# Macaron block: top-2 experts, causal linear attention, top-2 experts again

A Trainium2 kernel in raw Bass, and a series of changes to it. Each change is traced through the code, then its result is given.

The kernel handles 8192 tokens in 16 groups of 512 and runs a mixture-of-experts layer twice (`ffn[0]` 0 and 1), with linear attention fused into the second pass through `streams_of`. In each pass Activation and DVE, joined by Pool in the second, normalise tokens into `row` slots as high and low fp16 halves, PE computes logits, positions and the shared expert, and Pool scatters the rows to `routed` by indirect DMA. A second phase then takes 72 blocks of 256 rows: SP loads them into `xe`, PE applies the block's expert, and Pool scatters the results to `result`. Each engine has its own instruction stream, ordered by counting semaphores such as `s_placed_rows`, `s_scattered` and `s_block_T`. `phase_end` brings the five engines together between phases.

## The inputs

The reference program's inputs, by name, type and shape:

~~~text
L0_attn_x: float32 [32, 256, 128]
L0_attn_W_attn: float32 [128, 384]
L0_attn_b_attn: float32 [384]
L0_attn_W_proj: float32 [128, 128]
L0_attn_b_proj: float32 [128]
L0_ffn_gate_w: float32 [128, 8]
L0_ffn_Wg: float32 [8, 128, 352]
L0_ffn_Wu: float32 [8, 128, 352]
L0_ffn_Wd: float32 [8, 352, 128]
L0_ffn_Sg: float32 [128, 176]
L0_ffn_Su: float32 [128, 176]
L0_ffn_Sd: float32 [176, 128]
~~~

## The kernel

This version passes the check below. Parts that the changes do not touch are left out, as marked.

~~~python
import math
from contextlib import ExitStack
import concourse.bass as bass
from concourse import mybir
F32, F16, I32, U32 = mybir.dt.float32, mybir.dt.float16, mybir.dt.int32, mybir.dt.uint32
ALU = mybir.AluOpType
ACT = mybir.ActivationFunctionType
AX = mybir.AxisListType
P = 128
D = 128
E = 8
K = 2
FI = 352
FS = 176
B, S = 32, 256
T = B * S
TILE = P
NJ = 4
GT = NJ * TILE
NG = T // GT
HEADS, HD = 16, 8
BLK = 256
HALVES = BLK // P
NBLK = T * K // BLK + E
NC = 3
FP = NC * P
SC = 2
UNITS = SC
SW = FS // SC
REGION = T + BLK
ROWS = E * REGION + E * BLK
WORDS = 130
NOTOK = float(1 << 20)
SX, SWT, SH, SY, SBIAS = 10, 8, 2, 4, 10
SF = SX + SWT
ONE_ROW = 32
EPS_LN, EPS_DEN = 1e-5, 1e-6
VD = HD + 1
KVW = HEADS * HD * VD
PHASES = 5
LAST = 4
XE = 4
ROWS_AHEAD = 4
def macaron(nc, x, w_attn, b_attn, w_proj, b_proj, gate_w, wg, wu, wd, sg, su, sd, out):
    ctx = ExitStack()
    with ctx:
        def sb(name, shape, dt=F32):
            return ctx.enter_context(nc.sbuf_tensor(name, shape, dt))
        def ps(name, shape, dt=F32):
            return ctx.enter_context(nc.psum_tensor(name, shape, dt))
        def sem(name):
            return ctx.enter_context(nc.semaphore(name))
        routed = nc.dram_tensor("routed_rows", (ROWS, WORDS), F32).ap()
        result = nc.dram_tensor("expert_results", (K * T, D), F32).ap()
        X = sb("X", [P, T // P * D])
        PR = sb("PR", [P, NG * NJ * K])
        WGU = sb("WGU", [P, 2, 2 * E * FP], F16)
        WG, WU = WGU[:, :, 0:E * FP], WGU[:, :, E * FP:2 * E * FP]
        WD = sb("WD", [P, 2, E * NC * D], F16)
        GW = sb("GW", [P, 2, E], F16)
        SGW = sb("SGW", [P, 2, FS], F16)
        SUW = sb("SUW", [P, 2, FS], F16)
        SDW = sb("SDW", [P, 2, SC * D], F16)
        AW = sb("AW", [P, 2, 3 * D], F16)
        PW = sb("PW", [P, 2, D], F16)
        WSIZE = E * NC * D
# ... lines 67 to 104 left out
        lg = sb("lg", [P, NJ, E])
        top = sb("top", [P, NJ, E])
        which = sb("which", [P, NJ, E], U32)
        margin = sb("margin", [P, NJ])
        pick = sb("pick", [P, K, NJ, E])
        chosen = sb("chosen", [P, NJ, E], F16)
        posb = sb("posb", [P, NJ, E])
        pk = sb("pk", [P, K, NJ, E])
        th = sb("th", [P, NJ])
        idx = [sb(f"idx{v}", [P, K, NJ], U32) for v in range(ROWS_AHEAD)]
        ssil = sb("ssil", [SW, SC, GT])
        sh32 = sb("sh32", [SW, SC, GT])
        shT = sb("shT", [SW, 2, SC, GT], F16)
# ... lines 118 to 136 left out
        Y = [reused("p (j k d) -> p j k d", j=NJ, k=K, d=D) for u in range(2)]
        YL = [space[:, u * K * GT:(u + 1) * K * GT].rearrange("p (j k d) -> p j k d", j=NJ, k=K) for u in range(LAST)]
# ... lines 139 to 150 left out
        PSUM = ps("PSUM", [P, 8 * 512])
        def bank(n, m=1):
            return PSUM[:, 512 * n:512 * (n + m)]
        PT = bank(0).bitcast(F16)
        PL = bank(1)
        PG = [bank(2), bank(3)]
        PS = [[(bank(2), bank(4)), (bank(3), bank(5))], [(bank(2), bank(3)), (bank(2), bank(3))]]
        HIDDEN = [bank(4, 2)[0:SW, :].rearrange("p (c t) -> p c t", c=SC), sh32[:, :, :]]
        PQKV = bank(2, 2).rearrange("p (a c) -> p a c", a=2)
        PT32 = bank(0)
        PXN = bank(7).rearrange("p (j d) -> p j d", j=NJ)
        POS = [bank(6), bank(4)]
        KV0 = (3 * 512 - KVW) // 2
        PKV = bank(5, 3)[:, KV0:KV0 + KVW]
        PE_T = bank(7).bitcast(F16)
        PE_Y = bank(6)
# ... lines 167 to 171 left out
        s_logits, s_chosen, s_positions, s_placed_rows = sem("s_logits"), sem("s_chosen"), sem("s_positions"), sem("s_placed_rows")
        s_margin, s_tanh = sem("s_margin"), sem("s_tanh")
        s_shared_gates, s_shared_ups, s_shared_silu, s_shared_hidden, s_shared_high, s_shared_low, s_shared_out, s_shared_added = (
            sem("s_shared_gates"), sem("s_shared_ups"), sem("s_shared_silu"), sem("s_shared_hidden"), sem("s_shared_high"), sem("s_shared_low"), sem("s_shared_out"), sem("s_shared_added"))
        s_scattered = [sem(f"s_scattered{v}") for v in range(ROWS_AHEAD)]
        s_row_words, s_second_tokens = sem("s_row_words"), sem("s_second_tokens")
        s_row_ends, s_padded = sem("s_row_ends"), sem("s_padded")
        s_block_rows = [sem(f"s_block_rows{v}") for v in range(XE)]
        s_block_turned, s_block_T, s_block_products, s_block_silu, s_block_hidden, s_block_high, s_block_low, s_block_out, s_block_results, s_block_places = (
            sem("s_block_turned"), sem("s_block_T"), sem("s_block_products"), sem("s_block_silu"), sem("s_block_hidden"), sem("s_block_high"), sem("s_block_low"),
            sem("s_block_out"), sem("s_block_results"), sem("s_block_places"))
        s_carrier = sem("s_carrier")
        s_ticket = sem("s_ticket")
# ... lines 185 to 193 left out
        s_stored = sem("s_stored")
        def wait(eng, s, v):
            if not isinstance(v, int) or v > 0:
                eng.wait_ge(s, v)
        def phase_end(eng, n):
            eng.drain().then_inc(s_phase, 1)
            eng.wait_ge(s_phase, PHASES * n)
        def pairs(eng, first, last, step, tail=2, head=2):
            for n in range(first, first + head):
                step(n, n % 2)
            with eng.Fori(0, (last - first - head - tail) // 2) as i:
                step(i * 2 + (first + head), 0)
                step(i * 2 + (first + head + 1), 1)
            for n in range(last - tail, last):
                step(n, n % 2)
        def fours(eng, first, last, step):
            for n in range(first, first + XE):
                step(n, n % XE)
            with eng.Fori(0, (last - first - 2 * XE) // XE) as i:
                for v in range(XE):
                    step(i * XE + (first + XE + v), v)
            for n in range(last - XE, last):
                step(n, n % XE)
# ... lines 217 to 224 left out
        def streams_of(eng, step):
            step(-2, 0, False, False, True, False)
            step(-1, 1, False, True, True, False)
            step(0, 0, True, True, True, False)
            with eng.Fori(0, (NG - 4) // 2) as i:
                step(i * 2 + 1, 1, True, True, True, True)
                step(i * 2 + 2, 0, True, True, True, True)
            step(NG - 3, 1, True, True, True, True)
            step(NG - 2, 0, True, True, False, True)
            step(NG - 1, 1, True, False, False, True)
            step(NG, 0, False, False, False, True)
        def known(g):
            return 2 if g < 2 else 4 if g < 4 else 8 + (g - 4) // 4 * 4
        def weight_parts(w, b):
            if not isinstance(w, int) or w < 2:
                src = space[:, bass.ds(w * WSIZE + b * 2 * FI, 2 * FI)].rearrange("p (e i) -> p e i", e=2)
                return [([WGU[:, a, bass.ds(w * (E * FP) + b * 2 * FP, 2 * FP)].rearrange("p (e i) -> p e i", e=2)[:, :, 0:FI]
                          for a in range(2)], src)]
            v, e, q = expert_w[2].rearrange("p (e c h) -> p e c h", e=E, c=NC), slice(2 * b, 2 * b + 2), FI - 2 * P
            d = [WD[:, a, :].rearrange("p (e c h) -> p e c h", e=E, c=NC) for a in range(2)]
            return [([x[:, e, 0:NC - 1, :] for x in d], v[:, e, 0:NC - 1, :]), ([x[0:q, e, NC - 1, :] for x in d], v[0:q, e, NC - 1, :])]
        def cols(n, width, at=0, size=None):
            return bass.ds(n * width + at, width if size is None else size)
        def X3(n):
            return X[:, cols(n, GT)].rearrange("p (j d) -> p j d", j=NJ)
        block = ctx.enter_context(nc.Block())
        @block.sync
        def _(sp):
            def tokens(ap, g):
                return ap[g * GT:(g + 1) * GT, :].rearrange("(j p) d -> p j d", p=P)
# ... lines 255 to 279 left out
            def pads(f):
                wait(sp, s_row_ends, f + 1)
                ends = nc.values_load_multi_w_load_instructions(base_i[0:1, :], engines=[sp.engine], min_val=0,
                                                                max_val=(E - 1) * REGION + T,
                                                                skip_runtime_bounds_check_because="counts of tokens")[1]
                for at in ends:
                    sp.dma_start(routed[bass.ds(at, BLK), :].rearrange("(h p) w -> p h w", p=P),
                                 pad_rows[:, :, :]).then_inc(s_padded, 16)
                sp.wait_ge(s_padded, 16 * (E * (f + 2)))
            def load_block(f):
                def step(n, v):
                    m = n - f * NBLK
                    wait(sp, s_block_T, n - (XE - 1))
                    wait(sp, s_block_places, n - (XE - 1))
                    at = sp.value_load(row_i[0:1, bass.ds(m, 1)], min_val=0, max_val=ROWS - BLK)
                    sp.dma_start(xe[v][:, :, :], routed[bass.ds(at, BLK), :].rearrange("(h p) w -> p h w", p=P)
                                 ).then_inc(s_block_rows[v], 16)
                return step
            def results(g, h):
                return result[bass.ds(g * (GT * K) + h * (GT * K // 2), GT * K // 2), :].rearrange("(j p k) d -> p j k d", p=P, k=K)
            def load_results(g, u):
                wait(sp, s_combined, g - 1)
                for h in range(2):
                    sp.dma_start(Y[u][:, 2 * h:2 * h + 2, :, :], results(g, h)).then_inc(s_Y[u], 16)
# ... lines 304 to 306 left out
            sp.wait_ge(s_filled, 1)
            for e in range(E):
                sp.dma_start(routed[E * REGION + e * BLK:E * REGION + (e + 1) * BLK, :].rearrange("(h p) w -> p h w", p=P),
                             pad_rows[:, :, :]).then_inc(s_padded, 16)
            for f in range(2):
                pads(f)
                phase_end(sp, 2 * f + 1)
                fours(sp, f * NBLK, (f + 1) * NBLK, load_block(f))
                phase_end(sp, 2 * f + 2)
                if f == 0:
                    pairs(sp, 0, NG, load_results)
            def store(g):
                sp.wait_ge(s_combined, g + (NG + 1))
                sp.dma_start(out[bass.ds(g * GT, GT), :].rearrange("(j p) d -> p j d", p=P), X3(g)).then_inc(s_stored, 16)
            for u in range(LAST):
                load_last(u, u)
# ... lines 323 to 330 left out
        def _(pool):
# ... lines 332 to 364 left out
            for v in range(ROWS_AHEAD):
                pool.iota(row[v][:, :, WORDS - 2], [[K * TILE, NJ]], base=(v if v < 2 else v - ROWS_AHEAD) * K * GT, channel_multiplier=K,
                          allow_small_or_imprecise_dtypes=True)
            pool.drain().then_inc(s_constants, 1)
            def scatter(n, u):
                pool.wait_ge(s_placed_rows, n + 1)
                pool.wait_ge(s_row_words, n + 1)
                pool.tensor_tensor(ticket[:, u:u + 1], ones32[:, 0:1], ones32[:, 0:1], ALU.mult).then_inc(s_ticket, 1)
                for k in range(K):
                    for j in range(NJ):
                        pool.indirect_dma_start(routed, bass.IndirectOffsetOnAxis(ap=idx[u][:, k, j:j + 1], axis=0),
                                                row[u][:, j, :], None).then_inc(s_scattered[u], 16)
            def results(n, u):
                pool.wait_ge(s_block_results, n + 1)
                pool.tensor_tensor(carrier[:, u:u + 1], ones32[:, 0:1], ones32[:, 0:1], ALU.mult).then_inc(s_carrier, 1)
                for h in range(HALVES):
                    pool.indirect_dma_start(result, bass.IndirectOffsetOnAxis(ap=eidx[u][:, h:h + 1], axis=0),
                                            ey[u][:, h, :], None, bounds_check=K * T - 1, oob_is_err=False
                                            ).then_inc(s_results[u], 16)
            def low(n, dst, slot, high, s_high, s_low):
                pool.wait_ge(s_high, n + 1)
                pool.tensor_tensor(dst, xn[:, slot, :, :], high, ALU.subtract).then_inc(s_low, 1)
            def outer(m, q, a):
                pool.wait_ge(s_features, m * 2 + (q + 1))
                k4 = qk[:, q, a, D:2 * D].rearrange("p (h j i) -> p h j i", h=HEADS, j=1).to_broadcast([P, HEADS, VD, HD])
                v4 = val[:, q, a, :, :].rearrange("p h (j i) -> p h j i", i=1).to_broadcast([P, HEADS, VD, HD])
                pool.tensor_tensor(kv[:, q, a, :].rearrange("p (h j i) -> p h j i", h=HEADS, j=VD), k4, v4, ALU.mult
                                   ).then_inc(s_outer, 1)
            def combine(g, u):
                pool.wait_ge(s_weighed, g - 1)
                for k in range(K):
                    pool.tensor_tensor(X3(g), X3(g), Y[u][:, :, k, :], ALU.add)
                    last = pool.drain()
                last.then_inc(s_combined, 1)
            def row_low(n, u):
                low(n, row[u][:, :, D // 2:D].bitcast(F16), 0, row[u][:, :, 0:D // 2].bitcast(F16), s_norm_high, s_norm_low)
            for f in range(2):
                ffn[0] = f
                if f == 0:
                    fours(pool, 0, NG, scatter)
                else:
                    def step(m, u, route, attend, ready, settle):
                        if attend:
                            outer(m + 1, 1, 0)
                        if ready:
                            low(m + 2, xa[:, 1, :, :], 1, xa[:, 0, :, :], s_attn_high, s_attn_low)
                        if attend:
                            outer(m + 1, 1, 1)
                        if ready and not (isinstance(m, int) and m in (-2, NG - 3)):
                            combine(m + 3, 1 - u)
                        if route:
                            row_low(m + NG, u)
                        if ready:
                            outer(m + 2, 0, 0)
                            outer(m + 2, 0, 1)
                        if settle:
                            scatter(m + (NG - 1), 1 - u)
                    for q in range(2):
                        pool.memset(val[:, q, :, :, HD:VD], 1.0)
                    streams_of(pool, step)
                for v in range(ROWS_AHEAD):
                    pool.wait_ge(s_scattered[v], 16 * K * NJ * (NG // ROWS_AHEAD + (NG // 2 if f and v < 2 else 0)))
                phase_end(pool, 2 * f + 1)
                pairs(pool, f * NBLK, (f + 1) * NBLK, results)
                for u in range(2):
                    pool.wait_ge(s_results[u], 16 * HALVES * NBLK // 2 * (f + 1))
                phase_end(pool, 2 * f + 2)
        @block.scalar
        def _(act):
# ... lines 434 to 450 left out
            def norm_first(g, v, known):
                act.wait_ge(s_deviations, known)
                wait(act, s_norm_low, g)
                normalize(PXN, v, g)
            def high_first(g, v):
                wait(act, s_scattered[v], (g - v) * (16 * K * NJ // ROWS_AHEAD))
                act.activation(row[v][:, :, 0:D // 2].bitcast(F16), PXN, ACT.Copy).then_inc(s_norm_high, 1)
            def norm(n, u, g):
                act.wait_ge(s_deviations, g + (NG + 3))
                normalize(xn[:, 0, :, :], 0, g)
            def high(n, u, g):
                act.wait_ge(s_scattered[u], (g - u) * (16 * K * NJ // 2) + 16 * K * NJ * NG // ROWS_AHEAD)
                act.activation(row[u][:, :, 0:D // 2].bitcast(F16), xn[:, 0, :, :], ACT.Copy).then_inc(s_norm_high, 1)
            def evacuate(n, u):
                act.wait_ge(s_norm_turned, n + 1)
                act.activation(xT[u][:, :, :], PT[:, :].rearrange("p (a t) -> p a t", a=2), ACT.Copy).then_inc(s_xT, 1)
            def shared_silu(n, c):
                act.wait_ge(s_shared_gates, n * UNITS + (c + 1))
                act.activation(ssil[:, c, :], PS[ffn[0]][c][0][0:SW, :], ACT.Silu,
                               scale=2.0 ** -(SX + SWT)).then_inc(s_shared_silu, 1)
            def shared_high(n):
                act.wait_ge(s_shared_hidden, n * UNITS + UNITS)
                wait(act, s_shared_out, n)
                act.activation(shT[:, 0, :, :], HIDDEN[ffn[0]], ACT.Copy).then_inc(s_shared_high, 1)
            def tanh(n):
                act.wait_ge(s_margin, n + 1)
                act.activation(th[:, :], margin[:, :], ACT.Tanh, scale=0.5 * 2.0 ** -(SX + SWT)).then_inc(s_tanh, 1)
            def words(n, v, g):
                tanh(n)
# ... lines 480 to 485 left out
                for k in range(K):
                    last = act.activation(pr[:, :, k], th[:, :], ACT.Copy, scale=0.5 - k, bias=0.5)
                last.then_inc(s_row_words, 1)
            def norm_high(m):
                act.wait_ge(s_deviations, m + (NG + 1))
                normalize(xn[:, 1, :, :], 1, m)
                act.activation(xa[:, 0, :, :], xn[:, 1, :, :], ACT.Copy).then_inc(s_attn_high, 1)
# ... lines 493 to 537 left out
                def step(n, u):
                    silu(n, u)
                    hi(n - 1, 1 - u)
                    results(n - 2, u)
# ... lines 542 to 552 left out
            def first_ffn(n, v, i=None, b=None):
                u = v % 2
                edge = isinstance(n, int)
                if not edge or n < NG - 1:
                    evacuate(n + 1, 1 - u)
                shared_silu(n, 0)
                words(n, v, n)
                shared_silu(n, 1)
                if edge and n == 0:
                    norm_first(2, 2, 4)
                if not edge or n < NG - 2:
                    high_first(n + 2, (v + 2) % 4)
                shared_high(n)
                if not edge or n < NG - 3:
                    norm_first(n + 3, (v + 3) % 4, known(n + 3) if edge else i * 4 + (8 if b < 3 else 12))
                if not edge:
                    expert_weights(i, b)
                elif 10 <= n < 14:
                    expert_weights(2, n - 10)
# ... lines 572 to 626 left out
        def _(pe):
# ... lines 628 to 645 left out
            def logits(n, u):
                pe.wait_ge(s_xT, n + 1)
                if ffn[0] == 0:
                    wait(pe, s_placed_rows, n)
                for j in range(NJ):
                    t = slice(j * P, (j + 1) * P)
                    for a in range(2):
                        mm = pe.matmul(PL[:, j * 2 * E:(j + 1) * 2 * E], xT[u][:, a, t], GW[:, :, :], start=(a == 0), stop=(a == 1))
                mm.then_inc(s_logits, 1)
            def gate_up(n, u, c):
                gates, ups = PS[ffn[0]][c]
                w = slice(c * SW, (c + 1) * SW)
                xh = [xT[u][:, a, :] for a in range(2)]
                if ffn[0] == 0:
                    wait(pe, s_shared_low, n)
                elif c == 1:
                    pe.wait_ge(s_shared_silu, n * UNITS + 1)
                product(gates[0:SW, :], [SGW[:, 0, w], SGW[:, 1, w]], xh).then_inc(s_shared_gates, 1)
                if ffn[0] == 1 and c == 1:
                    pe.wait_ge(s_shared_hidden, n * UNITS + 1)
                product(ups[0:SW, :], [SUW[:, 0, w], SUW[:, 1, w]], xh).then_inc(s_shared_ups, 1)
# ... lines 667 to 688 left out
            def attention_transposes(m):
                pe.wait_ge(s_attn_low, m + 1)
                if not isinstance(m, int) or m > 1:
                    pe.wait_ge(s_yaT, m - 1)
                else:
                    wait(pe, s_xaT, m)
                transpose_group(lambda part, j: xa[:, part, j, :], s_attn_turned)
            def qkv_products(m, q, a):
                j = 2 * q + a
                if q == 0:
# ... lines 699 to 701 left out
                    else:
                        wait(pe, s_qkv_parts, m * 2)
                        wait(pe, s_features, m * 2)
                else:
                    pe.wait_ge(s_qkv_parts, m * 2 + 1)
# ... lines 707 to 709 left out
                product(PG[a][:, 0:3 * D], [xaT[:, 0, t], xaT[:, 1, t]], [AW[:, 0, :], AW[:, 1, :]], start=False
                        ).then_inc(s_qkv_products, 1)
            def running_sums(m, q, a):
                j = 2 * q + a
                pe.wait_ge(s_outer, m * NJ + (j + 1))
                wait(pe, s_sums_read, m * NJ + j)
                for lo, hi in ((0, 512 - KV0), (512 - KV0, 1024 - KV0), (1024 - KV0, KVW)):
                    mm = pe.matmul(PKV[:, lo:hi], upto[:, :], kv[:, q, a, lo:hi], start=True, stop=(a == 0))
                    if a:
                        mm = pe.matmul(PKV[:, lo:hi], ones32[:, :], kv[:, q, 0, lo:hi], start=False, stop=True)
                mm.then_inc(s_running_sums, 1)
            def y_transposes(m, route):
                pe.wait_ge(s_y, m + 1)
                if route:
                    pe.wait_ge(s_xT, m + NG)
                else:
                    pe.wait_ge(s_xaT, m + 2)
                for j in range(NJ):
                    mm = pe.transpose(PT32[:, j * P:(j + 1) * P], y32[:, j, :], ident32[:, :])
                mm.then_inc(s_y_turned, 1)
            def project(m):
                pe.wait_ge(s_yaT, m + 1)
                if not isinstance(m, int) or m > 1:
                    pe.wait_ge(s_shared_added, m + (NG - 1))
                pe.matmul(POS[1], rows_p[:, :], bias[:, 3 * D:4 * D].rearrange("p (j d) -> p j d", j=1).to_broadcast([P, NJ, D]),
                          start=True, stop=False)
                for j in range(NJ):
                    t = slice(j * P, (j + 1) * P)
                    mm = product(POS[ffn[0]][:, j * D:(j + 1) * D], [yaT[:, 0, t], yaT[:, 1, t]], [PW[:, 0, :], PW[:, 1, :]],
                                 start=False, stop=(j == NJ - 1))
                mm.then_inc(s_projected, 1)
            def block_transposes(n, v):
                pe.wait_ge(s_block_rows[v], (n - v) * (16 // XE) + 16)
                wait(pe, s_block_T, n)
                for part in range(2):
                    for h in range(HALVES):
                        at = part * BLK + h * P
                        mm = pe.transpose(PE_T[:, at:at + P],
                                          xe[v][:, h, part * D // 2:(part + 1) * D // 2].bitcast(F16), ident[:, :])
                mm.then_inc(s_block_turned, 1)
            numbers = [pe.alloc_register(f"number{b}") for b in range(XE + 2)]
            def experts_now():
                return [pe.snap(r, min_val=0, max_val=E - 1) for r in numbers]
            def block_gate_up(n, u, e):
                pe.wait_ge(s_block_T, n + 1)
                wait(pe, s_block_hidden, n - 1)
                for W, o in ((WG, 0), (WU, NC * BLK)):
                    for c in range(NC):
                        w = [W[:, a, bass.ds(e * FP + c * P, P)] for a in range(2)]
                        at = 1536 * u + o + c * BLK
                        mm = product(PSUM[:, at:at + BLK], w, [eT[u][:, 0, :], eT[u][:, 1, :]])
                mm.then_inc(s_block_products, 1)
            def block_down(n, u, e):
                pe.wait_ge(s_block_low, n + 1)
                wait(pe, s_block_results, n)
                for h in range(HALVES):
                    t = slice(h * P, (h + 1) * P)
                    for c in range(NC):
                        w = [WD[:, a, bass.ds(e * (NC * D) + c * D, D)] for a in range(2)]
                        mm = product(PE_Y[:, h * D:(h + 1) * D], [ehT[u][:, 0, c, t], ehT[u][:, 1, c, t]], w,
                                     start=(c == 0), stop=(c == NC - 1))
                mm.then_inc(s_block_out, 1)
            def experts(f):
                n0, n1 = f * NBLK, (f + 1) * NBLK
                def step(n, v, e, e_down=None, ahead=True, load=None):
                    u = v % 2
                    if ahead:
                        block_transposes(n + 1, (v + 1) % XE)
                    block_gate_up(n, u, e)
                    if load is not None:
                        pe.reg_load(numbers, exp_i[0:1, bass.ds(load, XE + 2)])
                    if e_down is not None:
                        block_down(n - 2, u, e_down)
                pe.reg_load(numbers, exp_i[0:1, 0:XE + 2])
                e = experts_now()
                block_transposes(n0, 0)
                step(n0, 0, e[0])
                step(n0 + 1, 1, e[1])
                with pe.Fori(0, (NBLK - 4) // XE) as i:
                    e = experts_now()
                    for b in range(XE):
                        step(i * XE + (n0 + 2 + b), (2 + b) % XE, e[b + 2], e[b], load=i * XE + XE if b == XE - 1 else None)
                e = experts_now()
                step(n1 - 2, 2, e[2], e[0])
                step(n1 - 1, 3, e[3], e[1], ahead=False)
                block_down(n1 - 2, 0, e[2])
                block_down(n1 - 1, 1, e[3])
            def keep_warm(count):
                for _ in range(count):
                    pe.matmul(bank(0), ident[:, :], AW[:, :, :].rearrange("p a n -> p (a n)")[:, 0:512], start=True, stop=True)
            pe.wait_ge(s_constants, 1)
            pe.wait_ge(s_weights_low, 2)
            def first_ffn(n, v, i=None, b=None):
                u = v % 2
                edge = isinstance(n, int)
                logits(n, u)
                if not edge or n < NG - 1:
                    transposes(n + 1, (v + 1) % 4)
                gate_up(n, u, 0)
                positions(n)
                gate_up(n, u, 1)
                if not edge or n > 0:
                    down(n - 1)
                if not edge or n < NG - 1:
                    pe.wait_ge(s_xT, n + 2)
                    keep_warm(4)
            def streams(m, u, route, attend, ready, settle):
# ... lines 817 to 821 left out
                    else:
                        pe.wait_ge(s_qkv_parts, (m + 1) * 2 + 2)
                        pe.wait_ge(s_features, (m + 1) * 2 + 2)
                    gate_up(n - 1, 1 - u, 0)
                if attend:
                    running_sums(m + 1, 0, 1)
                    keep_warm(6)
                if settle:
                    gate_up(n - 1, 1 - u, 1)
                if attend:
                    running_sums(m + 1, 1, 0)
                if ready:
                    attention_transposes(m + 2)
# ... lines 835 to 847 left out
                    else:
                        down(n - 1, m)
                if route:
                    if settle:
                        pe.wait_ge(s_placed_rows, n)
                    logits(n, u)
                if attend:
                    y_transposes(m + 1, route)
                if ready:
                    running_sums(m + 2, 0, 0)
                if attend:
                    project(m + 1)
                if route:
                    positions(n)
            ffn[0] = 0
            transposes(0, 0)
# ... lines 864 to 874 left out
        def _(dve):
            def low(dst, src, high, scale):
                return dve.scalar_tensor_tensor(out=dst, in0=src, scalar=float(2 ** scale), in1=high,
                                                op0=ALU.mult, op1=ALU.subtract)
# ... lines 879 to 888 left out
            def moments(slot, g):
                xs = X3(g)
                for j in range(NJ):
                    dve.bn_stats(stats[:, slot, j, :], xs[:, j, :])
                dve.drain()
                for j in range(NJ):
                    dve.bn_aggr(mv[:, slot, j, :], stats[:, slot, j, :])
            def deviations(count, first=0, last=2):
                q = slice(first, last)
                v, y, a = var[:, q, :], rstd[:, q, :], newton[:, q, :]
                dve.drain()
                dve.tensor_scalar(v, mv[:, q, :, 1], EPS_LN, 2.0 ** (-2 * SX), ALU.add, ALU.mult)
                dve.drain()
                dve.tensor_scalar(y.bitcast(I32), v.bitcast(I32), -0.5, float(0x5f3759df), ALU.mult, ALU.add)
                dve.drain()
                for _ in range(3):
                    dve.tensor_tensor(a, y, y, ALU.mult)
                    dve.drain()
                    dve.scalar_tensor_tensor(out=a, in0=a, scalar=-0.5, in1=v, op0=ALU.mult, op1=ALU.mult)
                    dve.drain()
                    dve.scalar_tensor_tensor(out=y, in0=a, scalar=1.5, in1=y, op0=ALU.add, op1=ALU.mult)
                    dve.drain()
                dve.scalar_tensor_tensor(out=shift[:, q, :], in0=mv[:, q, :, 0], scalar=-1.0, in1=y, op0=ALU.mult,
                                         op1=ALU.mult).then_inc(s_deviations, count)
            def choose(n, u, g):
                wait(dve, s_row_words, n)
                dve.wait_ge(s_logits, n + 1)
                dve.tensor_reduce(lg[:, :, :], PL[:, 0:NJ * 2 * E].rearrange("p (j b e) -> p j e b", j=NJ, b=2), AX.X, ALU.add)
                dve.drain()
                for j in range(NJ):
                    dve.max(top[:, j, :], lg[:, j, :])
                dve.drain()
                for j in range(NJ):
                    dve.max_index(which[:, j, :], top[:, j, :], lg[:, j, :])
                dve.tensor_tensor(margin[:, :], top[:, :, 0], top[:, :, 1], ALU.subtract).then_inc(s_margin, 1)
                dve.drain()
                dve.tensor_tensor(pick[:, :, :, :],
                                  expert_no[:, :, :].rearrange("p (k j) e -> p k j e", k=1).to_broadcast([P, K, NJ, E]),
                                  which[:, :, 0:K].rearrange("p j (k e) -> p k j e", e=1).to_broadcast([P, K, NJ, E]),
                                  ALU.is_equal)
                dve.drain()
                dve.tensor_tensor(chosen[:, :, :], pick[:, 0, :, :], pick[:, 1, :, :], ALU.add).then_inc(s_chosen, 1)
            def place(n, u, g):
                dve.wait_ge(s_positions, n + 1)
                pos = PL[:, 64:64 + (NJ + 1) * E].rearrange("p (j e) -> p j e", j=NJ + 1)
                bj = base[:, :].rearrange("p (j e) -> p j e", j=1).to_broadcast([P, NJ, E])
                dve.tensor_tensor(posb[:, :, :], pos[:, 0:NJ, :], bj, ALU.add)
                dve.drain()
                dve.tensor_tensor(base[:, :], base[:, :], pos[:, NJ, :], ALU.add)
                pb = posb[:, :, :].rearrange("p (k j) e -> p k j e", k=1).to_broadcast([P, K, NJ, E])
                dve.tensor_tensor(pk[:, :, :, :], pick[:, :, :, :], pb, ALU.mult)
                dve.drain()
                wait(dve, s_ticket, n - 1)
                dve.tensor_reduce(idx[u][:, :, :], pk[:, :, :, :], AX.X, ALU.max).then_inc(s_placed_rows, 1)
            def shared(n, c):
                dve.wait_ge(s_shared_silu, n * UNITS + (c + 1))
                dve.wait_ge(s_shared_ups, n * UNITS + (c + 1))
                dve.scalar_tensor_tensor(out=HIDDEN[ffn[0]][:, c, :], in0=PS[ffn[0]][c][1][0:SW, :], scalar=2.0 ** (SH - SX - SWT),
                                         in1=ssil[:, c, :], op0=ALU.mult, op1=ALU.mult).then_inc(s_shared_hidden, 1)
            def shared_low(n):
                dve.wait_ge(s_shared_high, n + 1)
                low(shT[:, 1, :, :], HIDDEN[ffn[0]], shT[:, 0, :, :], 0).then_inc(s_shared_low, 1)
            def shared_add(n, g):
                dve.wait_ge(s_shared_out, n + 1)
                xg = X[:, cols(g, GT)]
                dve.scalar_tensor_tensor(out=xg, in0=POS[ffn[0]], scalar=0.5 * 2.0 ** -(SH + SWT), in1=xg,
                                         op0=ALU.mult, op1=ALU.add).then_inc(s_shared_added, 1)
            def ends():
                dve.drain()
                dve.tensor_copy(base_i[:, :], base[:, :]).then_inc(s_row_ends, 1)
            def tables():
                dve.tensor_tensor(nb[:, :], base[:, :], region0[:, :], ALU.subtract)
# ... lines 961 to 986 left out
                dve.tensor_scalar(startb[:, :], eb[:, :], float(REGION), None, ALU.mult)
                dve.drain()
                dve.scalar_tensor_tensor(out=rowf[:, :], in0=rowf[:, :], scalar=float(BLK), in1=startb[:, :],
                                         op0=ALU.mult, op1=ALU.add)
                dve.tensor_scalar(eb[:, :], eb[:, :], float(E - 1), None, ALU.min)
                dve.drain()
                dve.tensor_copy(row_i[:, :], rowf[:, :])
                dve.tensor_copy(exp_i[:, 0:NBLK], eb[:, :])
                dve.tensor_copy(base[:, :], region0[:, :])
            def block_mult(n, u):
                dve.wait_ge(s_block_silu, n + 1)
                at = 1536 * u + NC * BLK
                dve.scalar_tensor_tensor(out=eh32[u][:, :], in0=PSUM[:, at:at + NC * BLK], scalar=2.0 ** (SH - SX - SWT),
                                         in1=esil[u][:, :], op0=ALU.mult, op1=ALU.mult).then_inc(s_block_hidden, 1)
            def block_in(n, v, m):
                dve.wait_ge(s_block_turned, n + 1)
                dve.tensor_copy(eT[v % 2][:, :, :], PE_T[:, 0:2 * BLK].rearrange("p (a t) -> p a t", a=2)).then_inc(s_block_T, 1)
                dve.scalar_tensor_tensor(out=places[:, cols(m, HALVES)], in0=xe[v][:, :, WORDS - 1], scalar=eb[:, bass.ds(m, 1)],
                                         in1=xe[v][:, :, WORDS - 2], op0=ALU.not_equal, op1=ALU.add).then_inc(s_block_places, 1)
            def block_low(n, u):
                dve.wait_ge(s_block_high, n + 1)
                low(ehT[u][:, 1, :, :], eh32[u][:, :].rearrange("p (c t) -> p c t", c=NC), ehT[u][:, 0, :, :], 0
                    ).then_inc(s_block_low, 1)
            def experts(f):
                n0, n1 = f * NBLK, (f + 1) * NBLK
                def step(n, v, ahead=True):
                    u = v % 2
                    if ahead:
                        block_in(n + 1, (v + 1) % XE, n + 1 - n0)
                    block_low(n - 1, 1 - u)
                    block_mult(n, u)
# ... lines 1018 to 1029 left out
            def combine_first(g):
                dve.wait_ge(s_Y[g], 16 * K)
                xs = X3(g)
                for k in range(K):
                    for j in range(NJ):
                        dve.scalar_tensor_tensor(out=xs[:, j, :], in0=Y[g][:, j, k, :],
                                                 scalar=PR[:, cols(g, NJ * K, j * K + k, 1)], in1=xs[:, j, :],
                                                 op0=ALU.mult, op1=ALU.add)
                    last = dve.drain()
                last.then_inc(s_combined, 1)
            def combine_last(g, u):
# ... lines 1041 to 1046 left out
                dve.wait_ge(s_weighed, g + (NG - 1))
                dve.tensor_tensor(xs, xs, YL[u][:, :, 1, :], ALU.add).then_inc(s_combined, 1)
            def features(m, q):
                dve.wait_ge(s_qkv_parts, m * 2 + (q + 1))
                dve.scalar_tensor_tensor(out=qk[:, q, :, :], in0=expo[:, q, :, :], scalar=2.0 ** SF, in1=PQKV[:, :, 0:2 * D],
                                         op0=ALU.min, op1=ALU.max).then_inc(s_features, 1)
            def attend(m, q, a):
                j = 2 * q + a
                dve.wait_ge(s_running_sums, m * NJ + (j + 1))
                q4 = qk[:, q, a, 0:D].rearrange("p (h j i) -> p h j i", h=HEADS, j=1).to_broadcast([P, HEADS, VD, HD])
                dve.tensor_tensor(prod[:, a, :].rearrange("p (h j i) -> p h j i", h=HEADS, j=VD),
                                  PKV[:, :].rearrange("p (h j i) -> p h j i", h=HEADS, j=VD), q4, ALU.mult).then_inc(s_sums_read, 1)
                dve.drain()
                dve.tensor_reduce(num[:, j, :, :], prod[:, a, :].rearrange("p (h j i) -> p h j i", h=HEADS, j=VD),
# ... lines 1061 to 1080 left out
            def row_low(n, u):
                dve.wait_ge(s_norm_high, n + 1)
                dve.tensor_tensor(row[u][:, :, D // 2:D].bitcast(F16), PXN,
                                  row[u][:, :, 0:D // 2].bitcast(F16), ALU.subtract).then_inc(s_norm_low, 1)
            def first_ffn(n, v, i=None, b=None):
                u = v % 2
                edge = isinstance(n, int)
                choose(n, v, n)
                place(n, v, n)
                if edge and n == 0:
                    dve.wait_ge(s_second_tokens, 32)
                    moments(2, 2)
                    moments(3, 3)
                    deviations(2, 2, 4)
                if edge and n == NG - 1:
                    ends()
                    tables()
                shared(n, 0)
                shared(n, 1)
                if not edge or n < NG - 2:
                    row_low(n + 2, (v + 2) % 4)
                if not edge or n > 0:
                    shared_add(n - 1, n - 1)
                if edge and n == 0:
                    dve.wait_ge(s_tokens, 16 * (NG - 4))
                if edge and n < 2:
                    moments(2 * n, 2 * n + 4)
                    moments(2 * n + 1, 2 * n + 5)
                if not edge:
                    moments(b, n + 6)
                if (edge and n == 1) or b == 3:
                    deviations(4, 0, 4)
                shared_low(n)
                if not edge:
                    expert_weights(i, b, i * 4 + (b + 2))
                elif 10 <= n < 14:
                    expert_weights(2, n - 10, n)
# ... lines 1118 to 1146 left out
            def streams(m, u, route, attending, ready, settle):
                n = m + NG
                end = isinstance(m, int) and m == NG
                if route:
                    moments(0, m)
                if route or ready:
                    deviations(1)
                if isinstance(m, int) and m == -2:
                    combine_first(1)
                if settle:
                    shared(n - 1, 0)
                if attending:
                    attend(m + 1, 0, 1)
# ... lines 1160 to 1202 left out
_INS = ['L0_attn_x', 'L0_attn_W_attn', 'L0_attn_b_attn', 'L0_attn_W_proj', 'L0_attn_b_proj', 'L0_ffn_gate_w',
        'L0_ffn_Wg', 'L0_ffn_Wu', 'L0_ffn_Wd', 'L0_ffn_Sg', 'L0_ffn_Su', 'L0_ffn_Sd']
def kernel(**inputs):
# ... lines 1206 to 1211 left out
    for name in _INS:
# ... lines 1213 to 1216 left out
        args.append(nc.dram_tensor(f"in_{name}_dram", a.shape, _mybir.dt.from_np(a.dtype), kind="ExternalInput").ap())
    args.append(nc.dram_tensor("out_0_dram", (T, D), _mybir.dt.float32, kind="ExternalOutput").ap())
# ... lines 1219 to 1222 left out
~~~

## The check

Each version is built for the chip and then run in the instruction-level simulator with its race detector on. The run must end, and the outputs must be finite and agree with the reference within bounds. A version can fail by a data race (a PSUM bank conflict among them), a semaphore race, a deadlock, NaN or inf, wrong values, a read of memory that it has not written, or a refusal by the build. The simulator fills memory that was never written with NaN and refuses most reads of bytes that still belong to an earlier tile.

## Change 1, to the kernel above

~~~diff
--- before.py
+++ after.py
@@ -368,7 +368,8 @@
             pool.drain().then_inc(s_constants, 1)
             def scatter(n, u):
                 pool.wait_ge(s_placed_rows, n + 1)
-                pool.wait_ge(s_row_words, n + 1)
+                if ffn[0] == 0:
+                    pool.wait_ge(s_row_words, n + 1)
                 pool.tensor_tensor(ticket[:, u:u + 1], ones32[:, 0:1], ones32[:, 0:1], ALU.mult).then_inc(s_ticket, 1)
                 for k in range(K):
                     for j in range(NJ):
@@ -406,14 +407,16 @@
                     def step(m, u, route, attend, ready, settle):
                         if attend:
                             outer(m + 1, 1, 0)
-                        if ready:
-                            low(m + 2, xa[:, 1, :, :], 1, xa[:, 0, :, :], s_attn_high, s_attn_low)
-                        if attend:
-                            outer(m + 1, 1, 1)
                         if ready and not (isinstance(m, int) and m in (-2, NG - 3)):
                             combine(m + 3, 1 - u)
                         if route:
                             row_low(m + NG, u)
+                        if attend:
+                            outer(m + 1, 1, 1)
+                        if ready:
+                            low(m + 2, xa[:, 1, :, :], 1, xa[:, 0, :, :], s_attn_high, s_attn_low)
+                        if settle:
+                            scatter(m + (NG - 1), 1 - u)
                         if ready:
                             outer(m + 2, 0, 0)
                             outer(m + 2, 0, 1)
~~~

The change makes `scatter` wait on `s_row_words` in the first pass only, moves `combine` and `row_low` ahead of `outer(m + 1, 1, 1)` and `low`, and adds a `scatter` call before `outer(m + 2, 0, 0)`. Two things are to be checked: whether every word of `row[1 - u]` is written before `scatter` sends it, and whether each group is scattered as often as the `s_scattered` waits count.

In the second pass `scatter(n, u)` keeps only `pool.wait_ge(s_placed_rows, n + 1)`. `place(n)` raises that count after `choose(n)`, whose `wait(dve, s_row_words, n)` covers the words of group n - 1, not n. The words of group n are still ordered another way: Activation issues `words(n)` before `shared_silu(n, 0)`, and DVE waits for that count in `shared(n, 0)` ahead of `place(n)`. The outcome does not rest on this.

The added `if settle:` call stands above `outer(m + 2, 0, 0)`, and the printed call with the same arguments still ends the step. Each of the 16 groups is scattered twice. At m = 1 both calls are `scatter(16, 0)` and both write `ticket[:, 0:1]`. The second waits for `s_placed_rows` at 17, which the first already saw, so no wait covers the first write. With one call per group, the column's next writer n + 2 follows `place(n + 2)`, which waits for `s_ticket` at n + 1.

The two Pool writes race. On a chip each core stores the same product in its own partitions in order, so this overwrite is harmless there. The doubled `s_scattered` counts could free `row[u]` early, but the extra sends are issued behind the second `ticket` write.

Verdict: it fails with a data race.

Result: the version failed with a data race.

~~~text
RaceCondition: Single-core race (core 0)
WRITE(ticket) without proper synchronization with prior op WRITE(ticket) which is Pool instruction #418, but this WRITE is only synchronized with Pool instructions through #417.
Prior Instruction I-1414 :  PL TensorTensor wait:S[s_placed_rows]>=R[Pool_tmp_1411] out=[dt.float32@ticket_set:[[4, 128], [1, 1]]] in=[dt.float32@ones32_set:[[128, 128], [1, 1]], dt.float32@ones32_set:[[128, 128], [1, 1]]] op=AluOpType.mult  update:S[s_ticket]++1
Current Instruction I-1448 :  PL TensorTensor wait:S[s_placed_rows]>=R[Pool_tmp_1411] out=[dt.float32@ticket_set:[[4, 128], [1, 1]]] in=[dt.float32@ones32_set:[[128, 128], [1, 1]], dt.float32@ones32_set:[[128, 128], [1, 1]]] op=AluOpType.mult  update:S[s_ticket]++1
~~~

## Change 2, to the kernel above

~~~diff
--- before.py
+++ after.py
@@ -747,13 +747,17 @@
                         mm = pe.transpose(PE_T[:, at:at + P],
                                           xe[v][:, h, part * D // 2:(part + 1) * D // 2].bitcast(F16), ident[:, :])
                 mm.then_inc(s_block_turned, 1)
-            numbers = [pe.alloc_register(f"number{b}") for b in range(XE + 2)]
-            def experts_now():
-                return [pe.snap(r, min_val=0, max_val=E - 1) for r in numbers]
-            def block_gate_up(n, u, e):
+            numbers = [pe.alloc_register(f"number{v}") for v in range(XE)]
+            def read_number(m, v):
+                pe.reg_load([numbers[v]], exp_i[0:1, bass.ds(m, 1)])
+            def number(v):
+                return pe.snap(numbers[v], min_val=0, max_val=E - 1)
+            def block_gate_up(n, u, e, ahead=None, v=0):
                 pe.wait_ge(s_block_T, n + 1)
                 wait(pe, s_block_hidden, n - 1)
                 for W, o in ((WG, 0), (WU, NC * BLK)):
+                    if o and ahead is not None:
+                        read_number(ahead, v)
                     for c in range(NC):
                         w = [W[:, a, bass.ds(e * FP + c * P, P)] for a in range(2)]
                         at = 1536 * u + o + c * BLK
@@ -771,27 +775,28 @@
                 mm.then_inc(s_block_out, 1)
             def experts(f):
                 n0, n1 = f * NBLK, (f + 1) * NBLK
-                def step(n, v, e, e_down=None, ahead=True, load=None):
-                    u = v % 2
-                    if ahead:
-                        block_transposes(n + 1, (v + 1) % XE)
-                    block_gate_up(n, u, e)
-                    if load is not None:
-                        pe.reg_load(numbers, exp_i[0:1, bass.ds(load, XE + 2)])
-                    if e_down is not None:
-                        block_down(n - 2, u, e_down)
-                pe.reg_load(numbers, exp_i[0:1, 0:XE + 2])
-                e = experts_now()
+                PASS = 2 * XE
+                def step(m, v, e, turn=True, down=True, read=True):
+                    n, u, w = m + n0, v % 2, (v + 1) % XE
+                    if turn:
+                        block_transposes(n + 1, w)
+                    block_gate_up(n, u, e[v], m + 1 if read else None, w)
+                    if read:
+                        e[w] = number(w)
+                    if down:
+                        block_down(n - 2, u, e[v - 2])
+                read_number(0, 0)
+                e = [number(0)] * XE
                 block_transposes(n0, 0)
-                step(n0, 0, e[0])
-                step(n0 + 1, 1, e[1])
-                with pe.Fori(0, (NBLK - 4) // XE) as i:
-                    e = experts_now()
-                    for b in range(XE):
-                        step(i * XE + (n0 + 2 + b), (2 + b) % XE, e[b + 2], e[b], load=i * XE + XE if b == XE - 1 else None)
-                e = experts_now()
-                step(n1 - 2, 2, e[2], e[0])
-                step(n1 - 1, 3, e[3], e[1], ahead=False)
+                step(0, 0, e, down=False)
+                step(1, 1, e, down=False)
+                with pe.Fori(0, (NBLK - 4) // PASS) as i:
+                    e = [number(v) for v in range(XE)]
+                    for b in range(PASS):
+                        step(i * PASS + (2 + b), (2 + b) % XE, e)
+                e = [number(v) for v in range(XE)]
+                for m in range(2 + (NBLK - 4) // PASS * PASS, NBLK):
+                    step(m, m % XE, e, turn=m < NBLK - 1, read=m < NBLK - 1)
                 block_down(n1 - 2, 0, e[2])
                 block_down(n1 - 1, 1, e[3])
             def keep_warm(count):
~~~

The change replaces the six-register load of expert numbers with four registers, each loaded one block ahead inside `block_gate_up`, and lengthens the `pe.Fori` body to eight blocks. Two things are to be checked: whether `e[v]` and `e[v - 2]` hold the experts of blocks `n` and `n - 2` at every step, and whether every value snapped by `number` comes from a register loaded before its use.

`NBLK` is 72 and `PASS` is 8, so two steps, 8 trips of 8 and `range(66, 72)` cover blocks 0 to 71. Block m has v = m % 4, and both loop starts, 2 and 66, keep that phase. Step m loads block m + 1 into register w = (v + 1) % 4, between the `WG` and `WU` products, which still use `e[v]`. Register w held block m - 3, whose `block_down` was issued in step m - 1. `e[v - 2]` is block m - 2, since Python's negative index takes v = 0 and 1 to entries 2 and 3. After the last step `e[2]` and `e[3]` are blocks 70 and 71.

`[number(0)] * XE` fills entries 1 to 3 with block 0's number, but steps 0 and 1 replace `e[1]` and `e[2]` before use. On the first trip `number(3)` snaps a register not yet loaded for this `f`. Step 2 then runs `read_number(3, 3)` and resnaps `e[3]`, and that step itself uses only `e[2]` and `e[0]`. Later trips find blocks m - 2, m - 1 and m in registers 0, 1 and 2. The last read is column 71, inside `exp_i[:, 0:NBLK]`.

Verdict: it passes the check.

Result: the version passed the check.

## Change 3, to the kernel above

~~~diff
--- before.py
+++ after.py
@@ -911,7 +911,8 @@
                 dve.scalar_tensor_tensor(out=shift[:, q, :], in0=mv[:, q, :, 0], scalar=-1.0, in1=y, op0=ALU.mult,
                                          op1=ALU.mult).then_inc(s_deviations, count)
             def choose(n, u, g):
-                wait(dve, s_row_words, n)
+                if ffn[0] == 0:
+                    wait(dve, s_row_words, n)
                 dve.wait_ge(s_logits, n + 1)
                 dve.tensor_reduce(lg[:, :, :], PL[:, 0:NJ * 2 * E].rearrange("p (j b e) -> p j e b", j=NJ, b=2), AX.X, ALU.add)
                 dve.drain()
@@ -926,6 +927,9 @@
                                   expert_no[:, :, :].rearrange("p (k j) e -> p k j e", k=1).to_broadcast([P, K, NJ, E]),
                                   which[:, :, 0:K].rearrange("p j (k e) -> p k j e", e=1).to_broadcast([P, K, NJ, E]),
                                   ALU.is_equal)
+                if ffn[0] == 1:
+                    dve.tensor_copy(row[u][:, :, WORDS - 1], which[:, :, 0])
+                    dve.tensor_scalar(row[u][:, :, WORDS - 2], row[u][:, :, WORDS - 2], float(2 * K * GT), None, ALU.add)
                 dve.drain()
                 dve.tensor_tensor(chosen[:, :, :], pick[:, 0, :, :], pick[:, 1, :, :], ALU.add).then_inc(s_chosen, 1)
             def place(n, u, g):
@@ -940,6 +944,11 @@
                 dve.drain()
                 wait(dve, s_ticket, n - 1)
                 dve.tensor_reduce(idx[u][:, :, :], pk[:, :, :, :], AX.X, ALU.max).then_inc(s_placed_rows, 1)
+            def probabilities(n, g):
+                dve.wait_ge(s_tanh, n + 1)
+                pr = PR[:, cols(g, NJ * K)].rearrange("p (j k) -> p j k", k=K)
+                for k in range(K):
+                    dve.tensor_scalar(pr[:, :, k], th[:, :], 0.5 - k, 0.5, ALU.mult, ALU.add)
             def shared(n, c):
                 dve.wait_ge(s_shared_silu, n * UNITS + (c + 1))
                 dve.wait_ge(s_shared_ups, n * UNITS + (c + 1))
~~~

The change limits the `s_row_words` wait in `choose` to the first pass, has `choose` write two words of `row[u]` in the second, and defines `probabilities`. Two things are to be checked: whether `which`, `margin` and the words of `row[u]` are overwritten only after their earlier readers finish, and whether the token numbers in `row[u][:, :, WORDS - 2]` advance exactly once per group.

`tanh(n)` on Activation reads `margin`, which `choose(n + 1)` overwrites; the dropped `wait(dve, s_row_words, n)` was the line in `choose` that counted that reader. The trouble is in the words of `row[u]`: a second writer. Of 130 words `high` fills 0 to 63, `row_low` 64 to 127, and the iota sets 128. Word 129, which `block_in` compares with the expert, is left for `words(n, v, g)` on Activation, counted by `s_row_words`. `scatter` still waits for that count at 17 and above, so Activation still runs `words` in the second pass.

`words(n)` begins with `tanh(n)`, released by `s_margin` at n + 1. `choose(n)` raises `s_margin` first and only afterwards issues `dve.tensor_copy(row[u][:, :, WORDS - 1], which[:, :, 0])`. Activation's write is ordered behind `margin` alone, and no semaphore counts the DVE copy for it. For group 16 both engines write word 129 of `row[0]` unordered, a data race.

The token-number add of 2048 per group is issued behind that copy, so word 129 is met first. `probabilities` is never called.

Verdict: it fails with a data race.

Result: the version failed with a data race.

~~~text
RaceCondition: Single-core race (core 0)
WRITE(row0) without proper synchronization with prior op WRITE(row0) which is DVE instruction #1004, but this WRITE is only synchronized with DVE instructions through #1002.
Prior Instruction I-8807 : DVE TensorCopy out=[dt.float32@row0_set+129:[[520, 128], [130, 4]]] in=[dt.uint32@which_set:[[32, 128], [8, 4]]] 
Current Instruction I-2461 : ACT Activation out=[dt.float32@row0_set+129:[[520, 128], [130, 4]]] in=[dt.uint32@which_set:[[32, 128], [8, 4]], 0, 1, 0] func=ActivationFunctionType.Copy 
~~~

## Change 4, on top of change 2

~~~diff
--- before.py
+++ after.py
@@ -108,7 +108,6 @@
         margin = sb("margin", [P, NJ])
         pick = sb("pick", [P, K, NJ, E])
         chosen = sb("chosen", [P, NJ, E], F16)
-        posb = sb("posb", [P, NJ, E])
         pk = sb("pk", [P, K, NJ, E])
         th = sb("th", [P, NJ])
         idx = [sb(f"idx{v}", [P, K, NJ], U32) for v in range(ROWS_AHEAD)]
@@ -799,9 +798,9 @@
                     step(m, m % XE, e, turn=m < NBLK - 1, read=m < NBLK - 1)
                 block_down(n1 - 2, 0, e[2])
                 block_down(n1 - 1, 1, e[3])
-            def keep_warm(count):
+            def keep_warm(count, to=bank(0)):
                 for _ in range(count):
-                    pe.matmul(bank(0), ident[:, :], AW[:, :, :].rearrange("p a n -> p (a n)")[:, 0:512], start=True, stop=True)
+                    pe.matmul(to, ident[:, :], AW[:, :, :].rearrange("p a n -> p (a n)")[:, 0:512], start=True, stop=True)
             pe.wait_ge(s_constants, 1)
             pe.wait_ge(s_weights_low, 2)
             def first_ffn(n, v, i=None, b=None):
@@ -830,7 +829,9 @@
                     gate_up(n - 1, 1 - u, 0)
                 if attend:
                     running_sums(m + 1, 0, 1)
-                    keep_warm(6)
+                    if not isinstance(m, int) or m > -1:
+                        pe.wait_ge(s_attention_added, m + 1)
+                    keep_warm(6, POS[1])
                 if settle:
                     gate_up(n - 1, 1 - u, 1)
                 if attend:
@@ -915,6 +916,25 @@
                     dve.drain()
                 dve.scalar_tensor_tensor(out=shift[:, q, :], in0=mv[:, q, :, 0], scalar=-1.0, in1=y, op0=ALU.mult,
                                          op1=ALU.mult).then_inc(s_deviations, count)
+            def deviations_later():
+                q = slice(0, 2)
+                work = PT32[:, 0:4 * 2 * NJ].rearrange("p (t q j) -> p t q j", t=4, q=2)
+                v, b, t, mean = work[:, 0, :, :], work[:, 1, :, :], work[:, 2, :, :], work[:, 3, :, :]
+                y = rstd[:, q, :]
+                dve.tensor_scalar(v, mv[:, q, :, 1], EPS_LN, 2.0 ** (-2 * SX), ALU.add, ALU.mult)
+                dve.tensor_copy(mean, mv[:, q, :, 0])
+                dve.drain()
+                dve.tensor_scalar(y.bitcast(I32), v.bitcast(I32), -0.5, float(0x5f3759df), ALU.mult, ALU.add)
+                dve.drain()
+                for k in range(3):
+                    dve.tensor_tensor(b, v, y, ALU.mult)
+                    dve.drain()
+                    dve.scalar_tensor_tensor(out=t, in0=b, scalar=-0.5, in1=y, op0=ALU.mult, op1=ALU.mult)
+                    dve.drain()
+                    dve.scalar_tensor_tensor(out=y, in0=t, scalar=1.5, in1=y, op0=ALU.add, op1=ALU.mult)
+                    dve.drain()
+                dve.scalar_tensor_tensor(out=shift[:, q, :], in0=mean, scalar=-1.0, in1=y, op0=ALU.mult,
+                                         op1=ALU.mult).then_inc(s_deviations, 1)
             def choose(n, u, g):
                 wait(dve, s_row_words, n)
                 dve.wait_ge(s_logits, n + 1)
@@ -937,10 +957,10 @@
                 dve.wait_ge(s_positions, n + 1)
                 pos = PL[:, 64:64 + (NJ + 1) * E].rearrange("p (j e) -> p j e", j=NJ + 1)
                 bj = base[:, :].rearrange("p (j e) -> p j e", j=1).to_broadcast([P, NJ, E])
-                dve.tensor_tensor(posb[:, :, :], pos[:, 0:NJ, :], bj, ALU.add)
+                dve.tensor_tensor(pos[:, 0:NJ, :], pos[:, 0:NJ, :], bj, ALU.add)
                 dve.drain()
                 dve.tensor_tensor(base[:, :], base[:, :], pos[:, NJ, :], ALU.add)
-                pb = posb[:, :, :].rearrange("p (k j) e -> p k j e", k=1).to_broadcast([P, K, NJ, E])
+                pb = pos[:, 0:NJ, :].rearrange("p (k j) e -> p k j e", k=1).to_broadcast([P, K, NJ, E])
                 dve.tensor_tensor(pk[:, :, :, :], pick[:, :, :, :], pb, ALU.mult)
                 dve.drain()
                 wait(dve, s_ticket, n - 1)
@@ -1155,7 +1175,7 @@
                 if route:
                     moments(0, m)
                 if route or ready:
-                    deviations(1)
+                    deviations_later()
                 if isinstance(m, int) and m == -2:
                     combine_first(1)
                 if settle:
~~~

The change computes the later deviations in PSUM through `deviations_later`, drops `posb` for an in-place add on `pos`, and points `keep_warm` in `streams` at `POS[1]`. Two things are to be checked: whether the `bn_aggr` results in `mv` have landed when `deviations_later` first reads them, and whether bank 0 holds nothing live and is untouched by other engines while `work` is in use.

`moments` issues four `bn_stats`, one `dve.drain()`, then four `bn_aggr` into `mv[:, slot, j, :]`, and returns with no drain behind them. This holds for slot 0 and slot 1 alike. `deviations` opened its work with `dve.drain()` before its first read of `mv`. `deviations_later` has no such line: after building views, its first instruction is `dve.tensor_scalar(v, mv[:, q, :, 1], ...)` with `q = slice(0, 2)`, reading the variances of both slots. In `streams`, `moments(0, m)` and `deviations_later()` stand next to each other.

Both sides run on DVE, but issue order is not enough. The Trainium skill's VectorE page says that the flush after each operation does not make a same-engine read-after-write safe; a statistic can be read stale by the next instruction. No semaphore or drain stands between the `bn_aggr` writes and that first read of `mv`, so the read is unordered against them, a data race.

`work` takes 32 columns of bank 0, while `keep_warm` in `streams` now writes `POS[1]`, bank 4. `work` receives its first value from the very instruction whose `mv` input is unordered, so the second place does not decide.

Verdict: it fails with a data race.

Result: the version failed with a data race.

~~~text
RaceCondition: Single-core race (core 0)
READ(mv) without proper synchronization with prior op WRITE(mv) which is DVE instruction #883, but this READ is only synchronized with DVE instructions through #882.
Prior Instruction I-10834 : DVE BNStatsAggregate out=[dt.float32@mv_set+8:[[32, 128], [1, 2]]] in=[dt.float32@stats_set+24:[[96, 128], [1, 6]]] 
Current Instruction I-10838 : DVE TensorScalarPtr out=[dt.float32@PSUM_set:[[4096, 128], [1, 8]]] in=[dt.float32@mv_set+1:[[32, 128], [2, 8]], 0.00001, 0.00000095367431640625] op0=AluOpType.add reverse0=False op1=AluOpType.mult reverse1=False apply_transpose=False is_tensor_scalar_addr=False is_scalar_tensor_tensor=False is_tensor_tensor_scan=False negate_second_output=False 
~~~
